# A change to a kernel

A Trainium2 kernel in Tile for eight cores. Each change is traced through the code before it is run; then its result is given, and at the end why.

## The reference

~~~python
import numpy as np
import jax
import jax.numpy as jnp
def _softmax(x, axis=-1):
    return jax.nn.softmax(x, axis=axis)
def _gelu(x):
    return jax.nn.gelu(x, approximate=True)
def _silu(x):
    return jax.nn.silu(x)
def _sigmoid(x):
    return jax.nn.sigmoid(x)
def _layernorm(x, axis=-1, eps=1e-05):
    m = jnp.mean(x, axis=axis, keepdims=True)
    v = jnp.var(x, axis=axis, keepdims=True)
    return (x - m) / jnp.sqrt(v + eps)
def _scatter_add(tgt, idx, src, axis=0):
    return tgt.at[idx].add(src)
def _segment_sum(src, seg, n):
    return jax.ops.segment_sum(src, seg, n)
kernel_name = 'mk_macaron_d1_jaxref_r8_f149ac'
def setup_float32(seed: int=0):
    np.random.seed(seed)
    _w = jnp.asarray
    def _L0_attn_setup():
        import jax, jax.numpy as jnp
        import numpy as np
        H = 512
        D = H // 4
        key = jax.random.key(0)
        k1, k2, k3, k4, k5 = jax.random.split(key, 5)
        x = jax.random.normal(k1, (4, 512, H), dtype=jnp.float32)
        s_in = 1.0 / np.sqrt(H)
        Wqkv = jax.random.normal(k2, (H, 3 * D), dtype=jnp.float32) * s_in
        bqkv = jax.random.normal(k3, (3 * D,), dtype=jnp.float32) * 0.01
        Wo = jax.random.normal(k4, (D, H), dtype=jnp.float32) * (1.0 / np.sqrt(D))
        bo = jax.random.normal(k5, (H,), dtype=jnp.float32) * 0.01
        return {'x': x, 'Wqkv': Wqkv, 'bqkv': bqkv, 'Wo': Wo, 'bo': bo}
    _L0_attn_in = _L0_attn_setup()
    def _L0_ffn_setup():
        import jax, jax.numpy as jnp
        import numpy as np
        TOP_K = 2
        key = jax.random.key(0)
        k0, k1, k2 = jax.random.split(key, 3)
        B, S, D, H, E = (4, 256, 512, 512, 8)
        sc = 1.0 / np.sqrt(D).astype(np.float32)
        x = jax.random.normal(k0, (B, S, D), dtype=jnp.float32)
        W_gate = jax.random.normal(k1, (D, E), dtype=jnp.float32) * sc
        b_gate = jnp.zeros((E,), dtype=jnp.float32)
        W_e = jax.random.normal(k2, (E, D, H), dtype=jnp.float32) * sc
        b_e = jnp.zeros((E, H), dtype=jnp.float32)
        return {'x': x, 'W_gate': W_gate, 'b_gate': b_gate, 'W_e': W_e, 'b_e': b_e}
    _L0_ffn_in = _L0_ffn_setup()
    _d = {'L0_attn_x': _L0_attn_in['x'], 'L0_attn_Wqkv': _L0_attn_in['Wqkv'], 'L0_attn_bqkv': _L0_attn_in['bqkv'], 'L0_attn_Wo': _L0_attn_in['Wo'], 'L0_attn_bo': _L0_attn_in['bo'], 'L0_ffn_W_gate': _L0_ffn_in['W_gate'], 'L0_ffn_b_gate': _L0_ffn_in['b_gate'], 'L0_ffn_W_e': _L0_ffn_in['W_e'], 'L0_ffn_b_e': _L0_ffn_in['b_e']}
    _x0 = _d['L0_attn_x']
    _d['L0_attn_x'] = jax.random.normal(jax.random.fold_in(jax.random.key(0), 1), (4, 256, 512), dtype=_x0.dtype)
    del _x0
    return _d
def reference_float32(L0_attn_x, L0_attn_Wqkv, L0_attn_bqkv, L0_attn_Wo, L0_attn_bo, L0_ffn_W_gate, L0_ffn_b_gate, L0_ffn_W_e, L0_ffn_b_e):
    def _L0_attn_ref(x, Wqkv, bqkv, Wo, bo):
        import jax, jax.numpy as jnp
        import numpy as np
        H = 512
        D = H // 4
        B, S, C = x.shape
        d = C // 4
        qkv = jnp.einsum('bsc,cf->bsf', x, Wqkv) + bqkv
        qkv = qkv.reshape(B, S, 3, d)
        q, k, v = (qkv[:, :, 0], qkv[:, :, 1], qkv[:, :, 2])
        scale = 1.0 / jnp.sqrt(jnp.float32(d)).astype(x.dtype)
        attn = jnp.einsum('bqd,bkd->bqk', q, k) * scale
        attn = jax.nn.softmax(attn, axis=-1)
        out = jnp.einsum('bqk,bkd->bqd', attn, v)
        return jnp.einsum('bqd,dc->bqc', out, Wo) + bo
    def _L0_ffn_ref(x, W_gate, b_gate, W_e, b_e):
        import jax, jax.numpy as jnp
        import numpy as np
        TOP_K = 2
        logits = x @ W_gate + b_gate
        _, top_idx = jax.lax.top_k(logits, TOP_K)
        y_all = jax.nn.relu(jnp.einsum('bsd,edh->bseh', x, W_e) + b_e)
        y = jnp.take_along_axis(y_all, top_idx[..., None], axis=2)
        return y.mean(axis=2)
    x = L0_attn_x
    x = x + 0.5 * _L0_ffn_ref(_layernorm(x, axis=-1), L0_ffn_W_gate, L0_ffn_b_gate, L0_ffn_W_e, L0_ffn_b_e)
    x = x + _L0_attn_ref(_layernorm(x, axis=-1), L0_attn_Wqkv, L0_attn_bqkv, L0_attn_Wo, L0_attn_bo)
    x = x + 0.5 * _L0_ffn_ref(_layernorm(x, axis=-1), L0_ffn_W_gate, L0_ffn_b_gate, L0_ffn_W_e, L0_ffn_b_e)
    return x
_drawn_inputs = setup_float32
def setup_float32(seed=0):
    import zlib
    import numpy as np
    out = dict(_drawn_inputs(seed))
    spreads = {'L0_ffn_b_gate': (0.0, 0.1), 'L0_ffn_b_e': (0.0, 0.1)}
    factors = {'L0_attn_bqkv': 2.964, 'L0_attn_bo': 4.171}
    for name, (base, spread) in spreads.items():
        noise = np.random.default_rng([zlib.crc32(name.encode()), seed]).standard_normal(out[name].shape)
        drawn = base * np.exp(spread * noise) if base else spread * noise
        out[name] = jnp.asarray(drawn.astype(out[name].dtype))
    for name, factor in factors.items():
        out[name] = (out[name] * factor).astype(out[name].dtype)
    return out
def setup_inputs():
    return {k: jnp.asarray(v).astype(jnp.bfloat16) for k, v in setup_float32(0).items()}
def reference(**inputs):
    out = reference_float32(**{k: v.astype(jnp.float32) for k, v in inputs.items()})
    return jax.tree.map(lambda v: v.astype(jnp.bfloat16), out)
~~~

## The kernel

This version passes the check below.

~~~python
import concourse.tile as tile
import concourse.bass as bass
from concourse import mybir
from concourse.masks import make_identity
from concourse.libnrt import PhysicalAddress, get_dma_mask_from_physical, logical_to_physical_core_id
BF = mybir.dt.bfloat16
F32 = mybir.dt.float32
AF = mybir.ActivationFunctionType
OP = mybir.AluOpType
AX = mybir.AxisListType
ENG = mybir.EngineType
EPS = 1e-5
PIECES = ((0, 256), (256, 512))
FULL = (0, 1, 4, 2)
NM = 2
MEXP = (0, 1, 4)
H = 512
QSCALE = 1.0 / (128.0 ** 0.5)
def input_shard_spec():
    return {"L0_attn_x": (("core_a", "core_b"), None, None)}
def phys_of(arm, r):
    lg = arm.logical - arm.logical % 8 + r
    return logical_to_physical_core_id(lg % 128, arm.node_id_4)
def kernel(tc, ins, outs):
    nc = tc.nc
    x = ins["L0_attn_x"]
    we = ins["L0_ffn_W_e"]
    be = ins["L0_ffn_b_e"]
    wg = ins["L0_ffn_W_gate"]
    bg = ins["L0_ffn_b_gate"]
    wqkv = ins["L0_attn_Wqkv"]
    bqkv = ins["L0_attn_bqkv"]
    wo = ins["L0_attn_Wo"]
    bo = ins["L0_attn_bo"]
    out = outs[0].rearrange("b (h p) f -> p (b h) f", p=128)
    def after(dma, inst):
        tc.add_manual_dep(dma.ins, inst.ins.name,
                          mybir.DependencyInfo(mybir.DependencyClass.Sync, mybir.DependencyReason.DATA),
                          reason="keep the DMA engines free for the exchange")
    with tc.sbuf_pool(name="sb", bufs=1) as sb, \
         tc.sbuf_pool(name="rb", bufs=6) as rb, \
         tc.psum_pool(name="pf", bufs=3) as pf, \
         tc.psum_pool(name="pr", bufs=NM) as pr, \
         tc.psum_pool(name="pt", bufs=2) as pt, \
         tc.psum_pool(name="pd", bufs=1) as pd, \
         tc.manual_schedule(engines={ENG.PE, ENG.DVE, ENG.Activation, ENG.SP, ENG.Pool}):
        xall = sb.tile([128, 2, 512], BF, name="xall")
        nc.sync.dma_start(out=xall[:, 0], in_=x[0, 0:128])
        nc.sync.dma_start(out=xall[:, 1], in_=x[0, 128:256])
        ones = sb.tile([128, 512], BF, name="ones")
        nc.vector.memset(ones[:], 1.0)
        par_ac = nc.scalar.snap(nc.scalar.partition_id() % 2)
        par_pl = nc.gpsimd.snap(nc.gpsimd.partition_id() % 2)
        par_dv = nc.vector.snap(nc.vector.partition_id() % 2)
        W = [sb.tile([128, 4, 512], BF, name=f"W{e}") for e in range(8)]
        def wsrc(par, j):
            src = par * 4 + j if j < 4 else (j - 4) + 4 - par * 4
            return we[bass.ds(src, 1)].rearrange("o (k p) h -> p (o k) h", p=128)
        wgs = sb.tile([128, 4, 8], BF, name="wgs")
        nc.sync.dma_start(out=wgs[:], in_=wg.rearrange("(k p) e -> p k e", p=128), allow_slow_non_contiguous=True)
        bgb = sb.tile([128, 8], BF, name="bgb")
        nc.sync.dma_start(out=bgb[:], in_=bg.rearrange("(o e) -> o e", o=1).to_broadcast([128, 8]))
        w0 = wsrc(par_ac, 0)
        nc.scalar.dma_start(out=W[0][:, 0:1], in_=w0[:, 0:1])
        nc.scalar.dma_start(out=W[0][:, 1:4], in_=w0[:, 1:4])
        nc.scalar.preload_act_table_set("natural_log_exp_and_others")
        par_sp = nc.sync.snap(nc.sync.partition_id() % 2)
        wos = sb.tile([128, 512], BF, name="wos")
        br1 = sb.tile([128, 512], BF, name="br1")
        br2 = sb.tile([128, 2, 512], BF, name="br2")
        w1, w2, w3 = (wsrc(par_sp, j) for j in (1, 2, 3))
        nc.sync.dma_start(out=W[1][:, 0:2], in_=w1[:, 0:2])
        nc.sync.dma_start(out=W[1][:, 2:4], in_=w1[:, 2:4])
        nc.sync.dma_start(out=br1[0:128:32, :], in_=be[bass.ds(par_sp * 4, 4)])
        nc.sync.dma_start(out=W[2][:, 0:2], in_=w2[:, 0:2])
        nc.sync.dma_start(out=W[2][:, 2:4], in_=w2[:, 2:4])
        bq = sb.tile([128, 3], BF, name="bq")
        nc.sync.dma_start(out=bq[:], in_=bqkv.rearrange("(j p) -> p j", p=128), allow_slow_non_contiguous=True)
        nc.sync.dma_start(out=W[3][:, 0:2], in_=w3[:, 0:2])
        nc.sync.dma_start(out=wos[:], in_=wo[:, :])
        nc.sync.dma_start(out=W[3][:, 2:4], in_=w3[:, 2:4])
        bob = sb.tile([128, 512], BF, name="bob")
        nc.sync.dma_start(out=bob[:], in_=bo.rearrange("(o f) -> o f", o=1).to_broadcast([128, 512]))
        boT = sb.tile([128, 4], BF, name="boT")
        nc.sync.dma_start(out=boT[:], in_=bo.rearrange("(k p) -> p k", p=128), allow_slow_non_contiguous=True)
        wq = sb.tile([128, 4, 384], BF, name="wq")
        nc.sync.dma_start(out=wq[:], in_=wqkv.rearrange("(k p) f -> p k f", p=128))
        nc.sync.dma_start(out=br2[0:96:32, 0, :], in_=be[bass.ds(par_sp * 4, 3)])
        nc.sync.dma_start(out=br2[96:97, 0, :], in_=be[bass.ds(4 - par_sp * 4, 1)])
        nc.sync.dma_start(out=br2[0:1, 1, :], in_=be[bass.ds(par_sp * 4 + 3, 1)])
        nc.sync.dma_start(out=br2[32:128:32, 1, :], in_=be[bass.ds(5 - par_sp * 4, 3)])
        nc.sync.dma_start(out=W[4][:], in_=wsrc(par_sp, 4))
        ident = sb.tile([128, 128], BF, name="ident")
        make_identity(nc, ident[:])
        cst = sb.tile([128, 2], F32, name="cst")
        nc.gpsimd.memset(cst[:, 0:1], -0.5)
        nc.gpsimd.memset(cst[:, 1:2], 0.5)
        bg4 = sb.tile([128, 8], BF, name="bg4")
        nc.gpsimd.tensor_scalar(bg4[:], bgb[:], 0.25, None, OP.mult)
        recv = sb.tile([128, 516], BF, name="recv")
        kv = sb.tile([128, 2, 128], BF, name="kv")
        kvr = sb.tile([128, 2, 128], BF, name="kvr")
        gat = [sb.tile([128, 8, b - a], BF, name=f"gat{a}") for a, b in PIECES]
        y_part = sb.tile([128, 516], BF, name="y_part")
        Mr = sb.tile([128, 512], BF, name="Mr")
        vwr = sb.tile([128, 512], BF, name="vwr")
        dmy = pd.tile([128, 512], F32, name="dmy", tag="dmy")
        def warm(n, N=512):
            for i in range(n):
                nc.tensor.matmul(dmy[:, 0:N], lhsT=ones[:, 0:128], rhs=ones[:, 0:N], start=True, stop=True)
        def stats(src, tag):
            st = sb.tile([128, 6], F32, name=f"st{tag}")
            mv = sb.tile([128, 2], F32, name=f"mv{tag}")
            nc.vector.bn_stats(st[:], src)
            nc.vector.bn_aggr(mv[:], st[:])
            return mv
        def center(src, mv, tag):
            xc = sb.tile([128, 512], BF, name=f"xc{tag}")
            for h in range(2):
                nc.vector.tensor_scalar(xc[:, 256 * h:256 * h + 256], src[:, 256 * h:256 * h + 256], mv[:, 0:1], None, OP.subtract)
            return xc
        def powers(ss, eps, signs, tag):
            v0 = sb.tile([128, 1], F32, name=f"v0{tag}")
            lv = sb.tile([128, 1], F32, name=f"lv{tag}")
            nc.gpsimd.tensor_scalar(v0[:], ss[:, 0:1], eps, None, OP.add)
            nc.scalar.activation(lv[:], ss[:, 1:2], AF.Ln, bias=v0[:])
            rs = []
            for i in signs:
                rs.append(sb.tile([128, 1], F32, name=f"rs{tag}{len(rs)}"))
                nc.scalar.activation(rs[-1][:], lv[:], AF.Exp, scale=0.5 * i)
            return rs
        def transpose_pe(xc):
            tps = []
            for h in range(2):
                tp = pt.tile([128, 2, 128], BF, name="tp")
                for k in range(2):
                    c = 128 * (2 * h + k)
                    nc.tensor.transpose(tp[:, k], xc[:, c:c + 128], ident[:])
                tps.append(tp)
            return tps
        def evac_T(tps, tag, engines):
            t = [sb.tile([128, 2, 128], BF, name=f"xT{tag}_{h}") for h in range(2)]
            for h in range(2):
                if engines[h] == "v":
                    nc.vector.tensor_copy(t[h][:], tps[h][:])
                else:
                    nc.scalar.copy(t[h][:], tps[h][:])
            return t
        def diag(col, f, tag):
            dg = sb.tile([128, 128], BF, name=f"dg{tag}")
            nc.vector.tensor_scalar(dg[:], ident[:], col, f, OP.mult, OP.mult)
            return dg
        def spread_pe(dg):
            bp = pt.tile([128, 128], F32, name="bp", tag="tp")
            nc.tensor.matmul(bp[:], lhsT=ones[:, 0:128], rhs=dg[:], start=True, stop=True)
            return bp
        def gate_pe(xT):
            lp = pt.tile([128, 8], F32, name="lp", tag="tp")
            for k in range(4):
                nc.tensor.matmul(lp[:], lhsT=xT[k // 2][:, k % 2], rhs=wgs[:, k], start=(k == 0), stop=(k == 3))
            return lp
        def gate_mask(lp, rs, std, tag):
            lg = sb.tile([128, 8], F32, name=f"lg{tag}")
            nc.vector.scalar_tensor_tensor(lg[:], bg4[:], std, lp if tag == "c" else lp[:], OP.mult, OP.add)
            m8 = sb.tile([128, 8], F32, name=f"m8{tag}")
            nc.vector.max(m8[:], lg[:])
            nc.vector.memset(m8[:, 2:8], 3.0e38)
            mr = sb.tile([128, 8], F32, name=f"mr{tag}")
            nc.vector.match_replace(mr[:], m8[:], lg[:], -3.0e38)
            mk = sb.tile([128, 8], F32, name=f"mk{tag}")
            for g in range(2):
                if g == 1 and tag != "c":
                    continue
                off = par_dv * 4 if g == 0 else 4 - par_dv * 4
                nc.vector.tensor_scalar(mk[:, 4 * g:4 * g + 4], mr[:, bass.ds(off, 4)], -1.0e38, rs, OP.is_le, OP.mult)
            return mk
        xsrc = {s: xall[:, bass.ds(par_dv if s == 0 else 1 - par_dv, 1), :].rearrange("p o f -> p (o f)") for s in (0, 1)}
        mv, xc, rs, xT, mk, sT = {}, {}, {}, {}, {}, {}
        sm = {}
        def sums1(s):
            sm[s] = sb.tile([128, 1], F32, name=f"sm{s}")
            xc[s] = sb.tile([128, 512], BF, name=f"xc{s}")
            nc.vector.tensor_scalar(xc[s][:], xsrc[s], 1.0 / H, 0.0, OP.mult, OP.add, accum_out=sm[s][:])
        def center1(s):
            if s not in sm:
                sums1(s)
            for h in range(2):
                cs = slice(256 * h, 256 * h + 256)
                nc.vector.tensor_scalar(xc[s][:, cs], xsrc[s][:, cs], sm[s][:], None, OP.subtract)
        def powers1(s):
            mv[s] = stats(xsrc[s], s)
            ve = sb.tile([128, 1], F32, name=f"ve{s}")
            rs[s] = sb.tile([128, 2], F32, name=f"rs{s}")
            nc.gpsimd.tensor_scalar(ve[:], mv[s][:, 1:2], 16.0, 16.0 * EPS, OP.mult, OP.add)
            nc.gpsimd.tensor_tensor(rs[s][:], ve[:].to_broadcast([128, 2]), cst[:, 0:2], OP.pow)
        units = [(0, 1), (0, 0), (1, 1), (2, 1), (3, 1), (1, 0), (2, 0), (3, 0)]
        psu, done = {}, {}
        def bank(u):
            if u not in psu:
                pool, tag = (pr, "res") if u in (3, 4) else (pd, "dmy") if u == 5 else (pf, "ps")
                psu[u] = pool.tile([128, 512], F32, name="psu", tag=tag)
            return psu[u]
        def halves1():
            if 7 not in psu:
                psu[7] = [pf.tile([128, 512], F32, name="psu", tag="ps"), pr.tile([128, 512], F32, name="psu", tag="res")]
            return [(o, slice(256 * h, 256 * h + 256)) for h, o in enumerate(psu[7])]
        def main1(u, ks=range(4)):
            e, s = units[u]
            if u == 7:
                for o, cs in halves1():
                    for k in ks:
                        nc.tensor.matmul(o[:, cs], lhsT=xT[s][k // 2][:, k % 2], rhs=W[e][:, k, cs], start=False, stop=(k == 3))
                return
            o = bank(u)
            for k in ks:
                done[u] = done.get(u, 0) + 1
                nc.tensor.matmul(o[:], lhsT=xT[s][k // 2][:, k % 2], rhs=W[e][:, k], start=(done[u] == 1), stop=(done[u] == 5))
        def bias1(us):
            for u in us:
                e, s = units[u]
                if u == 7:
                    for o, cs in halves1():
                        nc.tensor.matmul(o[:, cs], lhsT=sT[s][32 * e:32 * e + 1, :], rhs=br1[32 * e:32 * e + 1, cs], start=True, stop=False)
                    continue
                o = bank(u)
                done[u] = done.get(u, 0) + 1
                nc.tensor.matmul(o[:], lhsT=sT[s][32 * e:32 * e + 1, :], rhs=br1[32 * e:32 * e + 1, :], start=(done[u] == 1), stop=(done[u] == 5))
        xr = sb.tile([128, 512], F32, name="xr")
        yacc = sb.tile([128, 512], BF, name="yacc")
        sx = sb.tile([128, 1], F32, name="sx")
        su = sb.tile([128, 6], F32, name="su")
        sr = sb.tile([128, 2], F32, name="sr")
        sr6 = sb.tile([128, 1], F32, name="sr6")
        r7 = sb.tile([128, 512], BF, name="r7")
        def evac1(u):
            e, s = units[u]
            if u == 0:
                nc.scalar.activation(yacc[:], psu[u][:], AF.Relu, scale=mk[s][:, e:e + 1], accum_out=su[:, 0:1])
                return
            if u == 7:
                for h, (o, cs) in enumerate(halves1()):
                    nc.scalar.activation(r7[:, cs], o[:, cs], AF.Relu, scale=mk[s][:, e:e + 1], accum_out=sr[:, h:h + 1])
                return
            r = rb.tile([128, 512], BF, name="r")
            if u == 6:
                nc.scalar.activation(r[:], psu[u][:], AF.Relu, scale=mk[s][:, e:e + 1], accum_out=sr6[:])
                return r
            if u == 1:
                nc.scalar.activation(r[:], psu[u][:], AF.Relu, scale=mk[s][:, e:e + 1])
            else:
                nc.scalar.activation(r[:], psu[u][:], AF.Relu, scale=mk[s][:, e:e + 1], accum_out=su[:, u:u + 1])
            if s == 1:
                if u != 4:
                    nc.gpsimd.tensor_tensor(su[:, 0:1], su[:, 0:1], su[:, u:u + 1], OP.add)
                if u >= 3:
                    c, f = (512, su[:, 0:1]) if u == 3 else (514, su[:, 4:5])
                    nc.gpsimd.tensor_copy(y_part[:, c:c + 1], f)
                    nc.gpsimd.tensor_tensor(y_part[:, c + 1:c + 2], f, y_part[:, c:c + 1], OP.subtract)
                nc.vector.tensor_tensor(y_part[:, 0:512] if u == 4 else yacc[:], yacc[:], r[:], OP.add)
            return r
        def sT_make(dg, tag):
            bp = spread_pe(dg)
            t = sb.tile([128, 128], BF, name=f"sT{tag}")
            nc.scalar.copy(t[:], bp[:])
            return t
        warm(6)
        warm(1, 256)
        center1(1)
        tps1 = transpose_pe(xc[1])
        sums1(0)
        xT[1] = evac_T(tps1, 1, "va")
        center1(0)
        powers1(1)
        powers1(0)
        main1(0, (0,))
        tps0 = transpose_pe(xc[0])
        main1(0, (1, 2, 3))
        xT[0] = evac_T(tps0, 0, "aa")
        dg1 = diag(rs[1][:, 1:2], 0.25, 1)
        main1(1)
        lp1 = gate_pe(xT[1])
        mk[1] = gate_mask(lp1, rs[1][:, 0:1], rs[1][:, 1:2], 1)
        dg0 = diag(rs[0][:, 1:2], 0.25, 0)
        main1(2)
        main1(5, (0,))
        sT[1] = sT_make(dg1, 1)
        lp0 = gate_pe(xT[0])
        mk[0] = gate_mask(lp0, rs[0][:, 0:1], rs[0][:, 1:2], 0)
        main1(5, (1, 2, 3))
        sT[0] = sT_make(dg0, 0)
        bias1([0, 2, 3, 4])
        main1(3)
        main1(4)
        bias1([1, 5, 6, 7])
        wosc = sb.tile([128, 512], BF, name="wosc")
        wom = sb.tile([128, 1], F32, name="wom")
        nc.vector.tensor_scalar(wosc[:], wos[:], 1.0 / H, 0.0, OP.mult, OP.add, accum_out=wom[:])
        bqf = sb.tile([128, 3], F32, name="bqf")
        nc.gpsimd.tensor_copy(bqf[:], bq[:])
        bqb = sb.tile([128, 128], BF, name="bqb")
        nc.gpsimd.tensor_scalar(bqb[:], ones[:, 0:128], bqf[:, 0:1], QSCALE, OP.mult, OP.mult)
        womb = sb.tile([128, 1], BF, name="womb")
        nc.gpsimd.tensor_copy(womb[:], wom[:])
        nc.vector.tensor_scalar(wosc[:], wos[:], wom[:], None, OP.subtract)
        woTp = pt.tile([128, 4, 128], BF, name="woTp", tag="tp")
        for k in range(4):
            nc.tensor.transpose(woTp[:, k], wosc[:, 128 * k:128 * k + 128], ident[:])
        for u in (0, 2, 3, 4):
            evac1(u)
        woT = sb.tile([128, 4, 128], BF, name="woT")
        nc.vector.tensor_copy(woT[:], woTp[:])
        r1 = evac1(1)
        r5 = evac1(5)
        main1(6)
        bsp = pt.tile([128, 4], F32, name="bsp", tag="tp")
        nc.tensor.matmul(bsp[:], lhsT=ones[:, 0:128], rhs=boT[:], start=True, stop=True)
        main1(7)
        bm = sb.tile([128, 1], F32, name="bm")
        bsj = sb.tile([128, 4], F32, name="bsj")
        boTc = sb.tile([128, 4], F32, name="boTc")
        with tc.collective(replica_groups=[list(range(8))], shared_outs=[recv[:], kvr[:], vwr[:], Mr[:]] + [g[:] for g in gat], sems=3 + 2 * len(PIECES)) as cc:
            def pair_send(sem, *pairs):
                for arm in tc.SwitchCoreId([ENG.Pool], n=128):
                    pdst = phys_of(arm, (arm.logical % 8) ^ 1)
                    pa = PhysicalAddress.from_phys(pdst)
                    mask = get_dma_mask_from_physical(arm.pa.phys, pdst)
                    for dst, src in pairs:
                        cc.remote_dma(dst, src, remote_sem=cc.sems[sem], pid=pa.pnc, routing_id=pa.rid, dma_engine_mask=mask)
                    cc.wait_inc(cc.sems[sem], len(pairs) * bin(mask).count("1"), acquire=[dst for dst, src in pairs])
            pair_send(0, (recv[:], y_part[:]))
            nc.vector.scalar_tensor_tensor(xr[:], xsrc[0], 1.0, r1[:], OP.mult, OP.add, accum_out=sx[:])
            rr = sb.tile([128, 512], BF, name="rr")
            nc.vector.tensor_tensor(rr[:], recv[:, 0:512], r5[:], OP.add)
            nc.gpsimd.tensor_tensor(sx[:], sx[:], su[:, 5:6], OP.add)
            sy = sb.tile([128, 2], F32, name="sy")
            nc.gpsimd.tensor_tensor(sy[:], recv[:, 512:514], recv[:, 514:516], OP.add)
            nc.gpsimd.tensor_scalar(sx[:], sx[:], sy[:, 0:1], sy[:, 1:2], OP.add, OP.add)
            r6 = evac1(6)
            nc.vector.tensor_tensor(xr[:], xr[:], rr[:], OP.add)
            evac1(7)
            nc.scalar.activation(bsj[:], bsp[:], AF.Copy, scale=1.0 / H, accum_out=bm[:])
            m1 = sb.tile([128, 1], F32, name="m1")
            r67 = sb.tile([128, 512], BF, name="r67")
            nc.gpsimd.tensor_tensor(sx[:], sx[:], sr6[:], OP.add)
            nc.gpsimd.tensor_scalar(sx[:], sx[:], sr[:, 0:1], 1.0 / H, OP.add, OP.mult)
            nc.vector.tensor_tensor(r67[:, 0:256], r6[:, 0:256], r7[:, 0:256], OP.add)
            nc.vector.tensor_scalar(m1[:], sr[:, 1:2], 1.0 / H, sx[:], OP.mult, OP.add)
            q = nc.vector.tensor_tensor(r67[:, 256:512], r6[:, 256:512], r7[:, 256:512], OP.add)
            after(nc.sync.dma_start(out=W[5][:], in_=wsrc(par_sp, 5)), q)
            nc.gpsimd.tensor_scalar(boTc[:], boT[:], bm[:], None, OP.subtract)
            Mp = [pr.tile([128, 512], F32, name="res") for e in range(NM)]
            Ms = [sb.tile([128, 512], BF, name=f"M{e}") for e in range(NM)]
            def Mpart(e, *ks):
                for k in ks:
                    nc.tensor.matmul(Mp[e][:], lhsT=woT[:, k], rhs=W[e][:, k], start=(k == 0), stop=(k == 3))
            Mpart(0, 0, 1, 2, 3)
            nc.scalar.copy(Ms[0][:], Mp[0][:])
            xcb = sb.tile([128, 512], BF, name="xcb")
            junk = sb.tile([128, 512], BF, name="junk")
            ss1 = sb.tile([128, 2], F32, name="ss1")
            for h in range(2):
                cs = slice(256 * h, 256 * h + 256)
                nc.vector.scalar_tensor_tensor(xcb[:, cs], xr[:, cs], m1[:], r67[:, cs], OP.subtract, OP.add)
                nc.scalar.activation(junk[:, cs], xcb[:, cs], AF.Square, scale=(1.0 / H) ** 0.5, accum_out=ss1[:, h:h + 1])
            (rsb,) = powers(ss1, EPS, (-1,), "b")
            m1b = sb.tile([128, 1], F32, name="m1b")
            nc.gpsimd.tensor_scalar(m1b[:], bm[:], m1[:], None, OP.add)
            xr7 = sb.tile([128, 512], F32, name="xr7")
            nc.gpsimd.tensor_tensor(xr7[:], xr[:], r67[:], OP.add)
            Mpart(1, 0, 1)
            tps = []
            def Mhalf(h):
                cs = slice(256 * h, 256 * h + 256)
                nc.tensor.matmul(Mp[1][:, cs], lhsT=woT[:, 3], rhs=W[1][:, 3, cs], start=False, stop=(h == 1))
            for h in range(2):
                tp = pt.tile([128, 2, 128], BF, name="tp")
                for k in range(2):
                    c = 128 * (2 * h + k)
                    nc.tensor.transpose(tp[:, k], xcb[:, c:c + 128], ident[:])
                tps.append(tp)
                if h == 0:
                    Mpart(1, 2)
                else:
                    Mhalf(0)
            Gp = pf.tile([128, 8], F32, name="Gp", tag="ps")
            x2T = evac_T(tps, "b", "vv")
            kvq = pf.tile([128, 3, 128], F32, name="kvq", tag="ps")
            kvw = sb.tile([128, 2, 128], F32, name="kvw")
            qw = sb.tile([128, 128], F32, name="qw")
            def qkv(i, c, ks=range(4)):
                for k in ks:
                    nc.tensor.matmul(kvq[:, i], lhsT=wq[:, k, c:c + 128], rhs=x2T[k // 2][:, k % 2], start=(k == 0 and i != 1), stop=(k == 3 and i != 0))
            for ks in ((0, 1), (2, 3)):
                qkv(0, 128, ks)
                qkv(1, 256, ks)
                if ks[0] == 0:
                    Mhalf(1)
                    for k in range(4):
                        nc.tensor.matmul(Gp[:], lhsT=woT[:, k], rhs=wgs[:, k], start=(k == 0), stop=(k == 3))
            xT2 = sb.tile([128, 4, 128], BF, name="xT2")
            def xT2_make(k):
                nc.vector.tensor_scalar(xT2[:, k], x2T[k // 2][:, k % 2], boTc[:, k:k + 1], None, OP.add)
            xT2_make(0)
            xT2_make(1)
            nc.scalar.copy(kvw[:], kvq[:, 0:2])
            nc.scalar.copy(Ms[1][:], Mp[1][:])
            ps2 = {}
            def early(e, *ks, cs=slice(0, 512)):
                if e not in ps2:
                    ps2[e] = pr.tile([128, 512], F32, name="res") if e < NM else pd.tile([128, 512], F32, name="res4", tag="dmy")
                for k in ks:
                    nc.tensor.matmul(ps2[e][:, cs], lhsT=xT2[:, k], rhs=W[e][:, k, cs], start=(k == 0), stop=False)
            early(0, 0)
            early(0, 1, cs=slice(0, 256))
            dgb = diag(rsb[:, 0:1], 1.0, "b")
            rbc = spread_pe(dgb)
            xT2_make(2)
            xT2_make(3)
            early(0, 1, cs=slice(256, 512))
            qkv(2, 0)
            nc.scalar.activation(qw[:], kvq[:, 2], AF.Copy, scale=QSCALE)
            Gs = sb.tile([128, 8], BF, name="Gs")
            nc.scalar.copy(Gs[:], Gp[:])
            early(0, 2, 3)
            nc.vector.tensor_tensor(kv[:], kvw[:], rbc[:].rearrange("p (o k) -> p o k", o=1).to_broadcast([128, 2, 128]), OP.mult)
            pair_send(1, (kvr[:], kv[:]))
            vb = [sb.tile([128, 128], BF, name=f"vb{t}") for t in range(2)]
            nc.vector.tensor_scalar(vb[0][:], kv[:, 1], bqf[:, 2:3], None, OP.add)
            qT = sb.tile([128, 128], BF, name="qT")
            nc.vector.tensor_tensor(qT[:], qw[:], rbc[:], OP.mult)
            vw = [sb.tile([128, 512], BF, name="vw"), vwr]
            vwp = pf.tile([128, 512], F32, name="vwp", tag="ps")
            nc.tensor.matmul(vwp[:], lhsT=vb[0][:], rhs=wosc[:], start=True, stop=True)
            nc.scalar.copy(vw[0][:], vwp[:])
            pair_send(2, (Mr[:], Ms[0][:]), (vwr[:], vw[0][:]))
            Vx = []
            def Vx_make(t):
                tp = pt.tile([128, 128], BF, name="tpV", tag="tp")
                nc.tensor.transpose(tp[:], vb[t][:], ident[:])
                Vx.append(sb.tile([128, 128], BF, name=f"Vx{t}"))
                nc.scalar.copy(Vx[t][:], tp[:])
            sp = pf.tile([128, 256], F32, name="sp", tag="ps")
            for t, src in ((0, kv), (1, kvr)):
                nc.tensor.matmul(sp[:, 128 * t:128 * t + 128], lhsT=qT[:], rhs=src[:, 0], start=True, stop=False)
                nc.tensor.matmul(sp[:, 128 * t:128 * t + 128], lhsT=bqb[:], rhs=src[:, 0], start=False, stop=True)
                if t == 0:
                    Vx_make(0)
            nc.vector.tensor_scalar(vb[1][:], kvr[:, 1], bqf[:, 2:3], None, OP.add)
            nm = sb.tile([128, 1], F32, name="nm")
            smax = nc.vector.tensor_reduce(nm[:], sp[:], AX.X, OP.max, negate=True)
            for j in (6, 7):
                after(nc.sync.dma_start(out=W[j][:], in_=wsrc(par_sp, j)), smax)
            x1c = sb.tile([128, 512], F32, name="x1c")
            def x1c_make(h):
                cs = slice(256 * h, 256 * h + 256)
                nc.vector.scalar_tensor_tensor(x1c[:, cs], xr7[:, cs], m1b[:], bob[:, cs], OP.subtract, OP.add)
            x1c_make(0)
            early(1, 0)
            Vx_make(1)
            P = sb.tile([128, 256], BF, name="P")
            ssum = sb.tile([128, 1], F32, name="ssum")
            nc.scalar.activation(P[:], sp[:], AF.Exp, bias=nm[:], scale=1.0, accum_out=ssum[:])
            early(1, 1, 2, 3)
            PT = []
            for t in range(2):
                tp = pt.tile([128, 128], BF, name="tpP", tag="tp")
                nc.tensor.transpose(tp[:], P[:, 128 * t:128 * t + 128], ident[:])
                PT.append(sb.tile([128, 128], BF, name=f"PT{t}"))
                (nc.scalar.copy if t else nc.vector.tensor_copy)(PT[t][:], tp[:])
            early(4, 0, 1)
            rinv = sb.tile([128, 1], F32, name="rinv")
            nc.vector.reciprocal(rinv[:], ssum[:])
            x1c_make(1)
            Up = pf.tile([128, 128], F32, name="Up", tag="ps")
            oph = [pf.tile([128, 256], F32, name=f"op{h}", tag="ps") for h in range(2)]
            def attend(o, rhs):
                for t in range(2):
                    nc.tensor.matmul(o[:], lhsT=PT[t][:], rhs=rhs[t], start=(t == 0), stop=(t == 1))
            attend(oph[0], [v[:, 0:256] for v in vw])
            attend(Up, [v[:] for v in Vx])
            attend(oph[1], [v[:, 256:512] for v in vw])
            early(4, 2)
            early(4, 3, cs=slice(0, 256))
            Us = sb.tile([128, 128], BF, name="Us")
            nc.scalar.activation(Us[:], Up[:], AF.Copy, scale=rinv[:])
            uTp = pf.tile([128, 128], BF, name="uTp", tag="ps")
            nc.tensor.transpose(uTp[:], Us[:], ident[:])
            uT = sb.tile([128, 128], BF, name="uT")
            xcc = sb.tile([128, 512], BF, name="xcc")
            ss2 = sb.tile([128, 2], F32, name="ss2")
            for h in range(2):
                cs = slice(256 * h, 256 * h + 256)
                nc.vector.scalar_tensor_tensor(xcc[:, cs], oph[h][:], rinv[:], x1c[:, cs], OP.mult, OP.add)
                nc.scalar.activation(junk[:, cs], xcc[:, cs], AF.Square, scale=(16.0 / H) ** 0.5, accum_out=ss2[:, h:h + 1])
            stdc, rsc = powers(ss2, 16.0 * EPS, (1, -1), "c")
            tps = []
            for h in range(2):
                tp = pt.tile([128, 2, 128], BF, name="tp")
                for k in range(2):
                    c = 128 * (2 * h + k)
                    nc.tensor.transpose(tp[:, k], xcc[:, c:c + 128], ident[:])
                tps.append(tp)
                if h == 0:
                    early(4, 3, cs=slice(256, 512))
            x3T = [sb.tile([128, 2, 128], BF, name=f"xTc_{h}") for h in range(2)]
            nc.vector.tensor_copy(uT[:], uTp[:])
            nc.vector.tensor_copy(x3T[0][:], tps[0][:])
            nc.vector.tensor_copy(x3T[1][:], tps[1][:])
            x2 = [sb.tile([128, b - a], F32, name=f"x2{a}") for a, b in PIECES]
            nc.vector.scalar_tensor_tensor(x2[0][:], oph[0][:], rinv[:], x1c[:, 0:256], OP.mult, OP.add)
            nc.scalar.activation(x2[1][:], oph[1][:], AF.Copy, scale=rinv[:])
            nc.gpsimd.tensor_tensor(x2[1][:], x2[1][:], x1c[:, 256:512], OP.add)
            dgc = diag(stdc[:], 0.25, "c")
            rsum2 = sb.tile([128, PIECES[0][1]], BF, name="rsum2")
            rsum = sb.tile([128, 512], BF, name="rsum")
            (a0, b0), (a1, b1) = PIECES
            LAST = (14, 15)
            UNITS = {e: (e, 0, 512) for e in FULL}
            UNITS.update({u: (u, a0, b0) for u in (3, 5, 6, 7)})
            UNITS.update({u: (u - 8, a1, b1) for u in (11, 13, 14, 15)})
            BANKS = {6: (pt, "tp"), 7: (pt, "tp"), 13: (pr, "res"), 14: (pr, "res"), 15: (pd, "dmy")}
            ROWS = {0: (0, 0), 1: (1, 0), 2: (2, 0), 4: (3, 0), 3: (0, 1), 5: (1, 1), 6: (2, 1), 7: (3, 1)}
            def bank2(u):
                if u not in ps2:
                    pool, tag = BANKS.get(u, (pf, "ps"))
                    ps2[u] = pool.tile([128, 512], F32, name="ps2", tag=tag)
                return ps2[u]
            cnt2 = {e: 5 for e in MEXP}
            def add2(u, l, r):
                e, a, b = UNITS[u]
                cnt2[u] = cnt2.get(u, 0) + 1
                nc.tensor.matmul(bank2(u)[:, a:b], lhsT=l, rhs=r, start=(cnt2[u] == 1), stop=(cnt2[u] in (5, 6)))
            def main2(u, ks=range(4)):
                e, a, b = UNITS[u]
                for k in ks:
                    add2(u, x3T[k // 2][:, k % 2], W[e][:, k, a:b])
            def bias2(us):
                for u in us:
                    e, a, b = UNITS[u]
                    i, g = ROWS[e]
                    add2(u, sTc[32 * i:32 * i + 1, :], br2[32 * i:32 * i + 1, g, a:b])
            held = {}
            def evac2(u):
                e, a, b = UNITS[u]
                n = (b - a) // 2
                halves = [(slice(c, c + n), slice(c - a, c - a + n)) for c in (a, a + n)]
                r = rb.tile([128, b - a], BF, name="r" if u in FULL else "r2" if u < 8 else "r3")
                if u == 1:
                    nc.vector.tensor_scalar(r[:], bank2(u)[:], mkc[:, 1:2], 0.0, OP.mult, OP.max)
                    for t in x2:
                        nc.gpsimd.tensor_scalar(t[:], t[:], m2[:], None, OP.add)
                elif u == 2:
                    nc.vector.tensor_scalar(r[:], bank2(u)[:], mkc[:, e:e + 1], 0.0, OP.mult, OP.max)
                elif u in LAST:
                    for cs, rc in halves:
                        nc.scalar.activation(r[:, rc], bank2(u)[:, cs], AF.Relu, scale=mkc[:, e:e + 1])
                else:
                    nc.scalar.activation(r[:], bank2(u)[:, a:b], AF.Relu, scale=mkc[:, e:e + 1])
                if u in FULL:
                    held[u] = r
                    if u == FULL[-1]:
                        f0, f1, f2, f3 = (held[f] for f in FULL)
                        nc.vector.tensor_tensor(f0[:], f0[:], f1[:], OP.add)
                        nc.vector.tensor_tensor(f2[:], f2[:], f3[:], OP.add)
                        for c, d in PIECES:
                            nc.vector.tensor_tensor(rsum[:, c:d], f0[:, c:d], f2[:, c:d], OP.add)
                        for t, c, d in ((0, 0, 128), (0, 128, 256), (1, 0, 256)):
                            o = PIECES[t][0]
                            nc.gpsimd.tensor_tensor(x2[t][:, c:d], x2[t][:, c:d], rsum[:, o + c:o + d], OP.add)
                elif u == 3:
                    held[3] = r
                elif u in (5, 6):
                    nc.vector.tensor_tensor(rsum2[:], held[3][:] if u == 5 else rsum2[:], r[:], OP.add)
                    if u == 6:
                        for cs, rc in halves:
                            nc.vector.tensor_tensor(x2[0][:, rc], x2[0][:, rc], rsum2[:, rc], OP.add)
                elif e == 7:
                    for cs, rc in halves:
                        nc.vector.tensor_tensor(gat[u // 8][:, 0, rc], x2[u // 8][:, rc], r[:, rc], OP.add)
                else:
                    for cs, rc in halves:
                        nc.vector.tensor_tensor(x2[1][:, rc], x2[1][:, rc], r[:, rc], OP.add)
            def collect(p):
                a, b = PIECES[p]
                groups = [(range(0, 1), None)] + [(range(1, 4), 3 + 2 * p), (range(4, 8), 4 + 2 * p)]
                for arm in tc.SwitchCoreId([ENG.Pool, ENG.SP], n=128):
                    r_ = arm.logical % 8
                    p0 = phys_of(arm, 0)
                    for ranks, sem in groups:
                        lo, hi = ranks[0], ranks[-1] + 1
                        if r_ != 0:
                            if r_ in ranks:
                                pa = PhysicalAddress.from_phys(p0)
                                mask = get_dma_mask_from_physical(arm.pa.phys, p0)
                                cc.remote_dma(gat[p][:, r_], gat[p][:, 0], remote_sem=cc.sems[sem], pid=pa.pnc, routing_id=pa.rid, dma_engine_mask=mask)
                        else:
                            tot = sem and sum(bin(get_dma_mask_from_physical(phys_of(arm, q), p0)).count("1") for q in ranks if q)
                            if sem:
                                cc.wait_inc(cc.sems[sem], tot, acquire=[gat[p][:, lo:hi]])
                            nc.sync.dma_start(out=out[:, lo:hi, a:b], in_=gat[p][:, lo:hi])
            def Muse(e):
                nc.tensor.matmul(ps2[e][:], lhsT=uT[:], rhs=Mr[:] if e == 4 else Ms[e][:], start=False, stop=False)
            Muse(0)
            Muse(1)
            lpm = pt.tile([128, 16], F32, name="lpm", tag="tp")
            for k in range(4):
                nc.tensor.matmul(lpm[:, 0:8], lhsT=xT2[:, k], rhs=wgs[:, k], start=(k == 0), stop=False)
            nc.tensor.matmul(lpm[:, 0:8], lhsT=uT[:], rhs=Gs[:], start=False, stop=True)
            nc.tensor.matmul(lpm[:, 8:9], lhsT=uT[:], rhs=womb[:], start=True, stop=True)
            main2(2, (0, 1))
            bpc = spread_pe(dgc)
            Muse(4)
            main2(2, (2,))
            sTc = sb.tile([128, 128], BF, name="sTc")
            nc.scalar.copy(sTc[:], bpc[:])
            mkc = gate_mask(lpm[:, 0:8], rsc[:], stdc[:], "c")
            m2 = sb.tile([128, 1], F32, name="m2")
            nc.vector.tensor_tensor(m2[:], lpm[:, 8:9], m1b[:], OP.add)
            bias2([0, 1, 4, 2])
            main2(2, (3,))
            for u in FULL:
                evac2(u)
            main2(3)
            main2(5)
            bias2([3, 5, 6, 7, 13, 14, 15, 11])
            evac2(3)
            evac2(5)
            for u in (6, 7):
                main2(u)
                evac2(u)
            collect(0)
            for u in (11, 13, 14, 15):
                main2(u)
                evac2(u)
            collect(1)
~~~

## The check

Each version is built for the chip and then run in the instruction-level simulator with its race detector on. The run must end, and the outputs must be finite and agree with the reference within bounds. A version can fail by a data race, a semaphore race, a deadlock, NaN or inf, wrong values, a read of memory that it has not written, or a refusal by the build. The simulator fills memory that was never written with NaN and refuses most reads of bytes that still belong to an earlier tile. Tile gives a tile its slot at its first write; tiles of one tag take their slots in the order in which the code first writes them, while other ready work may be reordered; a deadlock over slots is found when the kernel is built. The race detector takes semaphore waits and drains, with what follows from them, as order. Queue order serves between TensorE's matmuls and transposes, except in the row-tile case below; on another engine it does not order a compute instruction's write after an earlier compute instruction's read, whatever the distance. It also counts as data races, when nothing orders them, two engines on one PSUM bank and 32-partition quadrant, reads included; two matmuls from different row tiles of one tiling mode into one bank and quadrant; and two Pool instructions in which different Q7 cores both read or both write the same 16 partitions, the cores being counted from each operand's start partition. A wait on an engine's compute instruction covers its earlier compute instructions. Most reads of SBUF or PSUM bytes last written under another tensor's name are refused, padding included.

## Change 1, to the kernel above

~~~diff
--- before.py
+++ after.py
@@ -256,7 +256,16 @@
                     c, f = (512, su[:, 0:1]) if u == 3 else (514, su[:, 4:5])
                     nc.gpsimd.tensor_copy(y_part[:, c:c + 1], f)
                     nc.gpsimd.tensor_tensor(y_part[:, c + 1:c + 2], f, y_part[:, c:c + 1], OP.subtract)
-                nc.vector.tensor_tensor(y_part[:, 0:512] if u == 4 else yacc[:], yacc[:], r[:], OP.add)
+                if u == 4:
+                    nc.vector.tensor_copy(y_part[:, 514:515], su[:, 4:5])
+                    nc.vector.tensor_tensor(y_part[:, 0:512], yacc[:], r[:], OP.add)
+                    nc.vector.tensor_tensor(y_part[:, 515:516], su[:, 4:5], y_part[:, 514:515], OP.subtract)
+                    return r
+                nc.vector.tensor_tensor(su[:, 0:1], su[:, 0:1], su[:, u:u + 1], OP.add)
+                nc.vector.tensor_tensor(yacc[:], yacc[:], r[:], OP.add)
+                if u == 3:
+                    nc.vector.tensor_copy(y_part[:, 512:513], su[:, 0:1])
+                    nc.vector.tensor_tensor(y_part[:, 513:514], su[:, 0:1], y_part[:, 512:513], OP.subtract)
             return r
         def sT_make(dg, tag):
             bp = spread_pe(dg)
@@ -331,17 +340,16 @@
             nc.vector.scalar_tensor_tensor(xr[:], xsrc[0], 1.0, r1[:], OP.mult, OP.add, accum_out=sx[:])
             rr = sb.tile([128, 512], BF, name="rr")
             nc.vector.tensor_tensor(rr[:], recv[:, 0:512], r5[:], OP.add)
+            sy = sb.tile([128, 1], F32, name="sy")
+            nc.vector.tensor_reduce(sy[:], recv[:, 512:516], AX.X, OP.add)
             nc.gpsimd.tensor_tensor(sx[:], sx[:], su[:, 5:6], OP.add)
-            sy = sb.tile([128, 2], F32, name="sy")
-            nc.gpsimd.tensor_tensor(sy[:], recv[:, 512:514], recv[:, 514:516], OP.add)
-            nc.gpsimd.tensor_scalar(sx[:], sx[:], sy[:, 0:1], sy[:, 1:2], OP.add, OP.add)
             r6 = evac1(6)
             nc.vector.tensor_tensor(xr[:], xr[:], rr[:], OP.add)
             evac1(7)
             nc.scalar.activation(bsj[:], bsp[:], AF.Copy, scale=1.0 / H, accum_out=bm[:])
             m1 = sb.tile([128, 1], F32, name="m1")
             r67 = sb.tile([128, 512], BF, name="r67")
-            nc.gpsimd.tensor_tensor(sx[:], sx[:], sr6[:], OP.add)
+            nc.gpsimd.tensor_scalar(sx[:], sx[:], sr6[:], sy[:], OP.add, OP.add)
             nc.gpsimd.tensor_scalar(sx[:], sx[:], sr[:, 0:1], 1.0 / H, OP.add, OP.mult)
             nc.vector.tensor_tensor(r67[:, 0:256], r6[:, 0:256], r7[:, 0:256], OP.add)
             nc.vector.tensor_scalar(m1[:], sr[:, 1:2], 1.0 / H, sx[:], OP.mult, OP.add)
~~~

### Trace

1. The diff, hunk by hunk.
- Hunk A, in `evac1` under `if s == 1`: one DVE add is replaced. For u == 4, DVE writes `y_part[:, 514:515]`, `y_part[:, 0:512]` and `y_part[:, 515:516]`, then returns. For u == 2 and 3, DVE adds `su[:, u:u+1]` into `su[:, 0:1]`, then does the `yacc` add. For u == 3, DVE also writes `y_part[:, 512:514]`. The lines above are context and stay, among them the `nc.gpsimd` copy and subtract into `y_part`.
- Hunk B, after `pair_send(0, ...)`: `sy` becomes a [128, 1] F32 tile written by a DVE `tensor_reduce` over `recv[:, 512:516]`. The two Pool instructions that formed and added the old `sy` go.
- Hunk C: Pool's `sx += sr6` becomes `sx + sr6 + sy` in one `tensor_scalar`.
- No PSUM bank, pool tag or semaphore index is touched.

2. Which Pool lines survive in hunk A? The hunk begins at `c, f = ...` and removes only the line `nc.vector.tensor_tensor(y_part[:, 0:512] if u == 4 else yacc[:], ...)`. Ahead of it, still in the kernel, is
`if u != 4: nc.gpsimd.tensor_tensor(su[:, 0:1], su[:, 0:1], su[:, u:u + 1], OP.add)`.
Nothing in the diff deletes this, so the body holds both the Pool sum and the new DVE sum.

3. The loop `for u in (0, 2, 3, 4)` by hand. Let a, b, c and d be the row sums that the ACTIVATEs leave in `su` columns 0, 2, 3 and 4.
- u = 0: ACT writes `su[:, 0:1]` = a and returns.
- u = 2 (expert 1, s = 1): Pool gives a+b. `u >= 3` is false. DVE `nc.vector.tensor_tensor(su[:, 0:1], su[:, 0:1], su[:, u:u + 1], OP.add)` gives a+2b. `yacc` becomes r0+r2, counted once.
- u = 3 (expert 2): Pool gives a+2b+c and puts its high and low parts in columns 512 and 513. DVE then gives a+2b+2c, and rewrites 512 and 513 from that value.
- u = 4 (expert 3): Pool skips the sum but writes 514 and 515 from d. DVE writes the same two columns again from the same d, and `y_part[:, 0:512]` = r0+r2+r3+r4.
The sent scalars total a+2b+2c+d, while the sent row sums to a+b+c+d. The excess is b+c.

4. Could the mixed Pool and DVE writes race first? Each accesses `su` or `y_part` under the tile's own name. Tile tracks RAW, WAR and WAW through the tile history and emits the semaphores, even with the engine order set by `manual_schedule`. Pool u=3 waits for DVE u=2, and DVE u=3 waits for Pool u=3. Every edge points backwards in trace order, so no cycle forms. The same-engine chains, such as DVE copy to 514 and later subtract reading it, are also tracked. The Trainium skill says the DVE DRAIN does not make such a read safe; the generated wait does. That also fixes the values of step 3 on every schedule.

5. Are the new DVE operands legal? `tensor_copy` and `tensor_tensor` have SBUF operands on 128 partitions, all starting in quadrant 0, so no instruction has inputs in different quadrants. BF16 columns at 512 to 515 are 2-byte aligned. Rounding in the copy is deliberate, since the subtract keeps the remainder. These close.

6. The send: `pair_send(0, (recv[:], y_part[:]))` reads all 516 columns. Columns 0:512, 512:514 and 514:516 are all written before it, and the DMA depends on the last writers, now on DVE. No unwritten byte is sent.

7. Hunk B: does the reduce sum the right things? Columns 512 to 515 are hi(S), lo(S), hi(d), lo(d), so `sy` is S+d, the total of the two old columns. The output is F32, so a low-precision accumulation check has no bf16 result to refuse. It follows the `wait_inc` with `acquire` on `recv`, and `rr` already reads `recv` there. The old second column has no remaining reader.

8. Hunk C: `sr6` is written by `evac1(6)`, traced before the new instruction, and `sy` by the reduce. Both scalars are F32 [128, 1], the form Pool used before with `sy[:, 0:1], sy[:, 1:2]`. `sx` then gets sum(x0+r1) + su5 + sr6 + sy, followed by sr and 1/H. The regrouping is arithmetically sound, so hunks B and C neither cause nor cancel the excess.

9. Does the excess reach an output, or does it cancel? `m1` is too large by δ = (b+c)/512 of the partner's experts. In the residual it cancels: `x1c` subtracts `m1b` = bm+m1, and `m2` = `lpm[:, 8:9]` + `m1b` adds it back. It does not cancel in `xcb`, which subtracts `m1` and is transposed into `x2T`. That feeds q, k and v, `xT2`, the gate (`lpm`, with uncentred `wgs`) and the second expert matmuls. `xcc` is built from `x1c` and carries the same -δ into `x3T` and `ss2`. No later step re-centres, and `W` is uncentred too.

10. How large is δ? `mk` is 0.25/std for a chosen expert, and W has scale 1/sqrt(512), so pre-activations are near unit normal and the mean of relu is about 0.4. One chosen expert gives a row mean of about 0.1. The doubled ones are two experts out of eight with top 2, so about 46 per cent of rows have δ near 0.1 or 0.2, against a row spread of about 1. That is far above bf16 rounding.

11. Effect on results: column sums of W and of the gate have about unit spread, so gate logits shift by about 0.1 times a unit normal, different per expert. Gaps between second and third logit are often only a few tenths, so a noticeable share of the affected rows chooses another expert in the last layer, changing 0.25·relu terms by tenths. Unflipped rows still move by a few hundredths before the relu scale. Everything stays finite: `powers` and `pow` see positive values. The exact bounds are not printed, which leaves some doubt.

12. Weighing: the sync, build, memory and shape checks close. The certain fault, on every schedule, is the double accumulation: the retained `nc.gpsimd` add and the new `nc.vector` add both fold su2 and su3 into `su[:, 0:1]`. It gives a wrong layer-norm mean, which is expected to show as finite values outside the bounds.

Verdict before the run: it gives wrong values (chance of passing: 8 in 100).

### Result

The version gave wrong values.

~~~text
AssertionError: relative error 7.337975e-02 > 2e-2
assert 0.07337975126409423 < 0.02
~~~

## Trying a fix

Step 3 already found this: `evac1` keeps its `nc.gpsimd` lines beside the new `nc.vector` ones, so `su[:, 0:1]` takes columns 2 and 3 twice. The message's relative error, 7.337975e-02 against 2e-2, fits that wrong mean. The repair removes the five leftover Pool lines, keeping the move to DVE.

~~~diff
--- before.py
+++ after.py
@@ -251,10 +251,4 @@
                 nc.scalar.activation(r[:], psu[u][:], AF.Relu, scale=mk[s][:, e:e + 1], accum_out=su[:, u:u + 1])
             if s == 1:
-                if u != 4:
-                    nc.gpsimd.tensor_tensor(su[:, 0:1], su[:, 0:1], su[:, u:u + 1], OP.add)
-                if u >= 3:
-                    c, f = (512, su[:, 0:1]) if u == 3 else (514, su[:, 4:5])
-                    nc.gpsimd.tensor_copy(y_part[:, c:c + 1], f)
-                    nc.gpsimd.tensor_tensor(y_part[:, c + 1:c + 2], f, y_part[:, c:c + 1], OP.subtract)
                 if u == 4:
                     nc.vector.tensor_copy(y_part[:, 514:515], su[:, 4:5])
~~~

With the Pool lines gone, each of the four sums enters the sent scalars once, and DVE alone writes columns 512 to 515 of `y_part`, all before the send. No tile, semaphore count or space total changes. What is left is a second fault that the wrong values could have hidden, in the reduce over `recv[:, 512:516]` or in the merged `sx` sum; both recount correctly, so this weighs little. Chance of passing: 94 in 100.

The patched version passed the check.

The run shows that the outputs come within the bounds once the duplicates are gone; the patched version was not run on a chip. The patch cures the fault and gives up no part of the change. "the five leftover Pool lines" is a miscount: the edit takes out six lines, which hold three Pool instructions. Of these only the add was wrong; the copy and the subtract wrote columns that DVE then rewrites. No run tested them apart.

## Why change 1 failed

An in-place add is not idempotent: ordering a second copy of it after the first makes the result certain, not right. The rule comes from the arithmetic of `evac1`. Before the change one engine, Pool, added each of `su` columns 2 and 3 into `su[:, 0:1]` once, which kept the sent scalars equal to the sum of the sent row. A chip would be harmed too, as the operations are ordered and simply compute the wrong number.

The trace in hindsight. Steps 2 and 3 decided it. Recounted, they hold, as do the 46 per cent (1 - 15/28) and the 0.25/std scale of step 10. The size estimates in steps 10 and 11 were rough and the bound was unprinted; the result settles that doubt. The patched version keeps the DVE sum, the `tensor_reduce` and the three-term `tensor_scalar`, which supports steps 5, 7 and 8 under this check.

To carry over. When an accumulation is moved from one engine to another, check that the old in-place add is deleted, and run the loop by hand to count how often each term enters the sum.
